# A change to a kernel

A Trainium2 kernel in raw Bass. Each change is traced through the code before it is run; then its result is given, and at the end why.

## The inputs

The reference program's inputs, by name, type and shape:

~~~text
x: float32 [6250, 128]
src: int32 [100000]
dst: int32 [100000]
edge_attr_128: float32 [100000, 128]
edge_type_16: int32 [100000]
edge_type_4: int32 [100000]
edge_weight: float32 [100000]
L0_gnn_Wq1: float32 [128, 128]
L0_gnn_bq1: float32 [128]
L0_gnn_Wk1: float32 [128, 128]
L0_gnn_bk1: float32 [128]
L0_gnn_Wv1: float32 [128, 128]
L0_gnn_bv1: float32 [128]
L0_gnn_We1: float32 [1, 128]
L0_gnn_Ws1: float32 [128, 128]
L0_gnn_bs1: float32 [128]
L0_gnn_Wq2: float32 [128, 128]
L0_gnn_bq2: float32 [128]
L0_gnn_Wk2: float32 [128, 128]
L0_gnn_bk2: float32 [128]
L0_gnn_Wv2: float32 [128, 128]
L0_gnn_bv2: float32 [128]
L0_gnn_We2: float32 [1, 128]
L0_gnn_Ws2: float32 [128, 128]
L0_gnn_bs2: float32 [128]
L1_gnn_W1: float32 [256, 256]
L1_gnn_b1: float32 [256]
L1_gnn_W2: float32 [256, 128]
L1_gnn_b2: float32 [128]
L1_gnn_ln_gamma: float32 [128]
L1_gnn_ln_beta: float32 [128]
L2_gnn_edge_embeddings: float32 [16, 32]
L2_gnn_basis_s: float32 [8, 288]
L2_gnn_coef_s: float32 [16, 8]
L2_gnn_b_s: float32 [16]
L2_gnn_basis_r: float32 [8, 288]
L2_gnn_coef_r: float32 [16, 8]
L2_gnn_b_r: float32 [16]
L3_gnn_W1: float32 [4, 128, 128]
L3_gnn_root1: float32 [128, 128]
L3_gnn_b1: float32 [128]
L3_gnn_W2: float32 [4, 128, 128]
L3_gnn_root2: float32 [128, 128]
L3_gnn_b2: float32 [128]
~~~

## The kernel

This version passes the check below. Parts that the changes do not touch are left out, as marked.

~~~python
from contextlib import ExitStack
import concourse.bass as bass
import numpy as np
from concourse import mybir
F32, BF16, I32 = mybir.dt.float32, mybir.dt.bfloat16, mybir.dt.int32
ALU, ACT, AX = mybir.AluOpType, mybir.ActivationFunctionType, mybir.AxisListType
P = 128
N, E, D = 6250, 100000, 128
H, C = 4, 32
R16, R4, RD, NBASIS = 16, 4, 32, 8
NW = -(-N // P)
NPAD = NW * P
# ... lines 13 to 16 left out
SB = -(-SLOTS // P)
# ... lines 18 to 20 left out
NCH = -(-SLOTS // CB)
NCH += NCH % 2
NPAIR = NCH // 2
assert NCH * CB <= SP and CB % 4 == 0
TC = -(-NTP // P)
G = 7
NG = NW // G
BIG = 1e30
NOWHERE = 1000000
KC = C + 1
KVW = D + H * KC
QW = H * KC
ACCW = D + 2 * H
EPS = 1e-5
# ... lines 35 to 41 stand in the diff
    def at(self, n):
        return self.base + n
def gnn_program(nc, a, out):
    ctx = ExitStack()
    signals = {}
    used = {}
    def signal(name):
        if name not in signals:
            signals[name] = Signal(ctx.enter_context(nc.semaphore(name)), 1 if name in FROM_ONE else 0)
        return signals[name]
    def stage_end(**counts):
        for name, n in counts.items():
            signals[name].base += n
    def dram(name, shape, dt):
        return nc.dram_tensor(name, shape, dt).ap()
    def chain(engine, sig, base=0):
        count = [0]
        def link(ins):
            count[0] += 1
            ins.then_inc(sig.sem, 1)
            engine.wait_ge(sig.sem, sig.at(base + count[0]))
        link.count = count
        return link
    kv_table = dram("kv_table", (NPAD, KVW), F32)
    v_steps = dram("v_steps", (P, NCH * CB * D), F32)
    skip_rows = dram("skip_rows", (P, NW * D), F32)
    agg_rows = dram("agg_rows", (P, NW * D), F32)
# ... lines 69 to 71 left out
    with ctx:
        def sb(stack, name, shape, dt=F32):
            used[name] = used.get(name, 0) + 1
            return stack.enter_context(nc.sbuf_tensor(f"{name}_{used[name]}", shape, dt))
        def pb(stack, name, shape, dt=F32):
            used[name] = used.get(name, 0) + 1
            return stack.enter_context(nc.psum_tensor(f"{name}_{used[name]}", shape, dt))
        x = sb(ctx, "x", [P, NW * D])
        ident = sb(ctx, "ident", [P, P])
# ... lines 81 to 98 left out
        def tables():
            done = ExitStack()
            with done:
# ... lines 102 to 108 left out
                last = sb(done, "last", [P, TC])
# ... lines 110 to 142 left out
                with nc.Block() as block:
                    @block.sync
                    def _(sp):
                        for name in FROM_ONE:
                            sp.sem_inc(signal(name).sem, 1)
# ... lines 148 to 152 left out
                        for to, of in loads:
                            sp.dma_start(to, of).then_inc(loaded.sem, 16)
                        sp.wait_ge(chained.sem, 100)
# ... lines 156 to 158 left out
                    def _(dve):
# ... lines 160 to 162 left out
                        dve.wait_ge(loaded.sem, 16 * 9)
# ... lines 164 to 169 left out
                        dve.wait_ge(turned.sem, 1)
# ... lines 171 to 175 left out
                        for h in range(2):
                            dve.tensor_copy(tile_row[:, h * half:(h + 1) * half], ps_row[0:1, h * 512:h * 512 + half])\
                               .then_inc(chained.sem, 1)
                            link.count[0] += 1
                        dve.wait_ge(chained.sem, link.count[0])
# ... lines 181 to 242 left out
                    def _(act_e):
                        for n, (_, to) in enumerate(to_turn):
                            act_e.wait_ge(turned.sem, n + 2)
                            at = n % 2 * 1024
                            act_e.copy(to[:, :].rearrange("e (p b) -> e b p", b=SB),
                                       ps_e[:, at:at + SP].rearrange("e (b p) -> e b p", b=SB)).then_inc(copied.sem, 1)
                    @block.gpsimd
                    def _(pool):
                        pool.wait_ge(idx_ready.sem, 1)
                        for b in range(SB):
                            at = bass.IndirectOffsetOnAxis(ap=tile_t_i[:, b:b + 1], axis=0)
                            pool.indirect_dma_start(pk[:, b, :, :].rearrange("p f e -> p (f e)"), None,
                                                    a["int_rows"], at).then_inc(gathered.sem, 16)
                            pool.indirect_dma_start(blocked(ew_t)[:, b, :], None, a["ew_rows"], at)\
                                .then_inc(gathered.sem, 16)
        def project(src, w_all, cols, load, n_loads, stores, window, group, n_links, first=None,
                    act_window=None, keep=None):
# ... lines 260 to 263 left out
                xg = sb(done, "xg", [P, G * D])
# ... lines 265 to 276 left out
                    def _(sp):
                        load(sp, loaded)
                        with sp.Fori(0, NG) as g:
                            sp.wait_ge(rows.sem, rows.at(g + 1))
                            for to, of in stores(g):
                                sp.dma_start(to, of).then_inc(stored.sem, 16)
                            sp.wait_ge(stored.sem, stored.at((g + 1) * (16 * n_stores)))
                            sp.sem_inc(rows_out.sem, 1)
# ... lines 285 to 306 left out
                    def _(pool):
                        with pool.Fori(0, NG) as g:
                            pool.wait_ge(turned.sem, turned.at(g))
                            pool.tensor_copy(xg[:, :], src[:, bass.ds(g * (G * D), G * D)]).then_inc(got.sem, 1)
# ... lines 311 to 363 left out
        def grouped(t):
            return t[:, :].rearrange("p (g c) -> p g c", g=G)
# ... lines 366 to 396 left out
                def group(dve, g, link):
                    link(dve.tensor_scalar(qx4[:, :, :, 0:C], sq3[:, :, D:2 * D].rearrange("p g (h c) -> p g h c", h=H),
                                           float(C) ** -0.5, None, ALU.mult))
                    link(dve.tensor_tensor(tmp4, qx4[:, :, :, 0:C],
                                           in_heads(we_b[:, :]).unsqueeze(1).to_broadcast([P, G, H, C]), ALU.mult))
                    link(dve.tensor_reduce(qx4[:, :, :, C], tmp4, AX.X, ALU.add))
                    split3(dve, link, qx, rest, parts)
# ... lines 404 to 410 left out
        def conv_scores(qsplit, alpha):
            done = ExitStack()
            with done:
# ... lines 414 to 433 left out
                GQ = CB // 4
# ... lines 435 to 451 left out
                    def _(sp):
                        with sp.Fori(0, NPAIR) as i:
                            for k in range(2):
                                sp.wait_ge(gathered[k].sem, gathered[k].at((i + 1) * (16 * CB)))
                                sp.dma_start(v_steps.rearrange("p (s c) -> p s c", c=D)[:, bass.ds((i * 2 + k) * CB, CB), :],
                                             kv4[:, k, :, 0:D]).then_inc(spilled[k].sem, 16)
                                sp.wait_ge(spilled[k].sem, spilled[k].at((i + 1) * 16))
                                sp.sem_inc(values_out[k].sem, 1)
# ... lines 460 to 512 left out
        def edge_softmax(score, lanes):
# ... lines 514 to 516 left out
            with done:
# ... lines 518 to 538 left out
                with nc.Block() as block:
# ... lines 540 to 565 left out
                    def _(dve):
                        count = [0]
                        def link(ins):
                            count[0] += 1
                            ins.then_inc(chained.sem, 1)
                            dve.wait_ge(chained.sem, chained.at(count[0]))
# ... lines 572 to 598 left out
                        def carries(back, cum):
# ... lines 600 to 603 left out
                            dve.sem_inc(ready.sem, 1)
                            dve.wait_ge(turned.sem, turned.at(2 * back + 1))
# ... lines 606 to 614 left out
                            dve.sem_inc(ready.sem, 1)
                            dve.wait_ge(turned.sem, turned.at(2 * back + 2))
# ... lines 617 to 644 left out
                        dve.sem_inc(ready.sem, 1)
                        edge_softmax.linked = count[0]
                    @block.scalar
                    def _(act_e):
                        act_e.wait_ge(ready.sem, ready.at(5))
                        for h in range(heads):
                            act_e.activation(a3[:, h, :], a3[:, h, :], ACT.Exp).then_inc(weighed.sem, 1)
                        for h in range(heads):
                            act_e.wait_ge(out_turned.sem, out_turned.at(h + 1))
                            act_e.copy(s3.rearrange("e (p b) h -> e b p h", b=SB)[:, :, :, h],
                                       ps_a[:, h % 2 * 1024:h % 2 * 1024 + SP].rearrange("e (b p) -> e b p", b=SB))\
                                 .then_inc(out_copied.sem, 1)
                stage_end(sm_turned_in=heads, sm_taken=heads, sm_chain=edge_softmax.linked, sm_turned=4,
                          sm_out_turned=heads, sm_out_copied=heads, sm_weighed=heads, sm_ready=5)
        def aggregate(acc, width, rhs, fill, scale=None, extra=None, extra_width=0, clear=True):
            done = ExitStack()
            with done:
                RING, AHEAD = 4, 3
                onehot = sb(done, "onehot", [P, RING * 2 * P])
                ps_s = pb(done, "ps_s", [P, RING * 512])
                hot, added, cleared = signal("ag_hot"), signal("ag_added"), signal("ag_cleared")
                read = (signal("ag_read0"), signal("ag_read1"))
                total = width + extra_width
                one = lambda m, j: onehot[:, (m % RING * 2 + j) * P:(m % RING * 2 + j + 1) * P]
                with nc.Block() as block:
                    filled = fill(block, read)
                    @block.tensor
                    def _(pe):
                        with pe.Fori(0, NPAIR) as i:
                            for n in range(2 * CP):
# ... lines 675 to 680 left out
                                pe.wait_ge(added.sem, added.at(i * (2 * CP) + max(n - RING + 1, 0)))
                                to = ps_s[:, n % RING * 512:n % RING * 512 + total]
# ... lines 683 to 686 left out
                                for j in range(2):
                                    last_mm = pe.matmul(to[:, 0:width], one(n, j), rhs(k, 2 * m + j),
                                                        start=(j == 0), stop=(j == 1))
                                last_mm.then_inc(read[k].sem, 1)
                    @block.vector
                    def _(dve):
                        def make_onehots(g, n):
                            for j in range(2):
                                cell = bass.ds(g * 2 + j, 1)
                                if scale is None:
                                    last = dve.tensor_scalar(one(n, j), iota_row[:, :], dloc_e[:, cell], None, ALU.is_equal)
                                else:
                                    last = dve.tensor_scalar(one(n, j), iota_row[:, :], dloc_e[:, cell], scale[:, cell],
                                                             ALU.is_equal, ALU.mult)
                            last.then_inc(hot.sem, 1)
                        for n in range(AHEAD):
                            make_onehots(n, n)
                        if clear:
                            dve.memset(acc[:, :], 0.0).then_inc(cleared.sem, 1)
                            dve.wait_ge(cleared.sem, cleared.at(1))
                        with dve.Fori(0, NPAIR) as i:
                            for n in range(2 * CP):
                                k, m = divmod(n, CP)
                                if m == 0:
                                    _, ws = nc.values_load_multi_w_load_instructions(
# ... lines 712 to 718 left out
                                dve.wait_ge(read[k].sem, read[k].at(i * CP + m + 1))
                                dve.wait_ge(added.sem, added.at(i * (2 * CP) + n))
                                at = acc[:, bass.ds(ws[m] * total, total)]
                                dve.tensor_tensor(at, at, ps_s[:, n % RING * 512:n % RING * 512 + total], ALU.add)\
                                   .then_inc(added.sem, 1)
# ... lines 724 to 730 stand in the diff
                pv = sb(done, "pv", [P, 2 * CB * ACCW])
                eb = sb(done, "eb", [P, 2 * CB * D]) if with_edges else None
                v_in, pv_made, e_in = ((signal(n + "0"), signal(n + "1")) for n in ("cs_v_in", "cs_pv_made", "cs_e_in"))
                vb4 = vb[:, :].rearrange("p (k s c) -> p k s c", k=2, s=CB)
                pv4 = pv[:, :].rearrange("p (k s c) -> p k s c", k=2, s=CB)
# ... lines 736 to 741 stand in the diff
                        with sp.Fori(0, NPAIR) as i:
                            for k in range(2):
                                sp.wait_ge(pv_made[k].sem, pv_made[k].at(i * per_pv))
                                sp.dma_start(vb4[:, k], v_steps.rearrange("p (s c) -> p s c", c=D)
                                             [:, bass.ds((i * 2 + k) * CB, CB), :]).then_inc(v_in[k].sem, 16)
                                if with_edges:
                                    sp.wait_ge(read[k].sem, read[k].at(i * CP))
                                    _, ts = nc.values_load_multi_w_load_instructions(
                                        pair_of[0:1, bass.ds((i * 2 + k) * CP, CP)],
                                        engines=(mybir.EngineType.SP,), min_val=0, max_val=NTP)
                                    for m in range(CP):
# ... lines 753 to 758 stand in the diff
                            for k in range(2):
                                pool.wait_ge(read[k].sem, read[k].at(i * CP))
                                pool.wait_ge(v_in[k].sem, v_in[k].at((i + 1) * 16))
                                chunk = bass.ds((i * 2 + k) * CB, CB)
# ... lines 763 to 767 left out
                                pool.tensor_tensor(pv4[:, k, :, D + H:ACCW], w3[:, chunk, :],
                                                   ew_e[:, chunk].unsqueeze(2).to_broadcast([P, CB, H]), ALU.mult)\
                                    .then_inc(pv_made[k].sem, 1)
                    return [(pv_made, per_pv)] + ([(e_in, 16 * CP)] if with_edges else [])
# ... lines 772 to 778 stand in the diff
            done = ExitStack()
            with done:
                we_b = sb(done, "we_b", [P, D])
                rec = sb(done, "rec", [P, NW * H])
                pe_ = sb(done, "pe_", [P, NW * H])
                loaded, chained, stored = signal("cf_loaded"), signal("cf_chain"), signal("cf_stored")
                acc3 = acc[:, :].rearrange("p (w c) -> p w c", w=NW)
                y3 = y[:, :].rearrange("p (w c) -> p w c", w=NW)
                rec3 = rec[:, :].rearrange("p (w h) -> p w h", h=H)
                pe3 = pe_[:, :].rearrange("p (w h) -> p w h", h=H)
                counts = {}
                with nc.Block() as block:
# ... lines 791 to 797 stand in the diff
                            sp.wait_ge(stored.sem, stored.at(16))
                    @block.vector
                    def _(dve):
                        link = chain(dve, chained)
# ... lines 802 to 808 stand in the diff
                            link(dve.tensor_tensor(to, to, part, ALU.add))
                            link(dve.tensor_tensor(part, pe3[:, :, h:h + 1].to_broadcast([P, NW, C]),
                                                   we_b[:, h * C:(h + 1) * C].unsqueeze(1).to_broadcast([P, NW, C]), ALU.mult))
                            link(dve.tensor_tensor(to, to, part, ALU.add))
# ... lines 813 to 862 stand in the diff
                b2_b = sb(done, "b2_b", [P, D])
                gamma_b = sb(done, "gamma_b", [P, D])
                beta_b = sb(done, "beta_b", [P, D])
# ... lines 866 to 886 stand in the diff
                                 (gamma_b[:, :], a["L1_gnn_ln_gamma"].partition_broadcast(P)),
# ... lines 888 to 904 stand in the diff
                                act_e.wait_ge(made.sem, made.at(g))
# ... lines 906 to 923 stand in the diff
                                j, half = divmod(n, 2)
                                for k in range(2):
                                    last_mm = pe.matmul(ps_h[:, n * 512:n * 512 + HALF],
                                                        w1[:, k * 2 * D + j * D:k * 2 * D + (j + 1) * D],
# ... lines 928 to 933 stand in the diff
                                for j in range(2):
# ... lines 935 to 960 stand in the diff
            done = ExitStack()
            with done:
                basis = sb(done, "basis", [NBASIS, 2 * (2 * D + RD)])
                coef = sb(done, "coef", [NBASIS, 2 * R16])
# ... lines 965 to 969 left out
                loaded, made, chained = signal("rw_loaded"), signal("rw_made"), signal("rw_chain")
                IN = 2 * D + RD
                with nc.Block() as block:
                    @block.sync
                    def _(sp):
                        loads = [(emb[:, :], a["edge_embeddings_t"])]
                        for n, k in enumerate("sr"):
                            loads += [(basis[:, n * IN:(n + 1) * IN], a[f"L2_gnn_basis_{k}"]),
                                      (coef[:, n * R16:(n + 1) * R16], a[f"coef_{k}_t"]),
                                      (bias_b[:, n * R16:(n + 1) * R16], a[f"L2_gnn_b_{k}"].partition_broadcast(P))]
                        for to, of in loads:
                            sp.dma_start(to, of).then_inc(loaded.sem, 16)
                    @block.tensor
                    def _(pe):
                        pe.wait_ge(loaded.sem, 16 * 7)
                        for n in range(2):
# ... lines 986 to 990 left out
                            last_mm = pe.matmul(ps_r[0:RD, n * R16:(n + 1) * R16], basis[:, n * IN + 2 * D:(n + 1) * IN], c,
                                                start=True, stop=True)
                        last_mm.then_inc(made.sem, 1)
                        pe.wait_ge(chained.sem, 3)
                        pe.matmul(ps_w[:, 256:256 + 2 * R16], ones[0:RD, :], prod[:, :], start=True, stop=True)\
                          .then_inc(made.sem, 1)
                    @block.vector
                    def _(dve):
                        link = chain(dve, chained)
                        dve.wait_ge(made.sem, 1)
                        link(dve.tensor_copy(wrel[:, :], ps_w[:, 0:4 * R16]))
                        for n in range(2):
                            link(dve.tensor_tensor(prod[:, n * R16:(n + 1) * R16], ps_r[0:RD, n * R16:(n + 1) * R16],
                                                   emb[:, :], ALU.mult))
                        dve.wait_ge(made.sem, 2)
                        link(dve.tensor_tensor(rel_b[:, :], ps_w[:, 256:256 + 2 * R16], bias_b[:, :], ALU.add))
        def relation_project(wrel, rel_b, dsplit, xnm):
            done = ExitStack()
            with done:
# ... lines 1010 to 1019 left out
                def group(dve, g, link):
                    split3(dve, link, d_out, rest, parts)
                    link(dve.tensor_copy(xnm[:, bass.ds(g * (G * 2 * R16), G * 2 * R16)], nm_out[:, :]))
# ... lines 1023 to 1028 left out
        def relation_scores(dsplit, score, typed):
            done = ExitStack()
            with done:
# ... lines 1032 to 1036 left out
                total = sb(done, "total", [P, CB])
# ... lines 1038 to 1047 left out
                with nc.Block() as block:
                    @block.gpsimd
                    def _(pool):
                        with pool.Fori(0, NPAIR) as i:
                            for k in range(2):
# ... lines 1053 to 1056 left out
                                pool.sem_inc(issuing.sem, 1)
# ... lines 1058 to 1063 left out
                    def _(act_e):
                        with act_e.Fori(0, NPAIR) as i:
                            for k in range(2):
                                act_e.wait_ge(st_made[k].sem, st_made[k].at(i))
                                act_e.dma_start(dl3[:, k, :], dloc_slots[0, bass.ds((i * 2 + k) * (CB * P), CB * P)]
                                                .partition_broadcast(P)).then_inc(dl_in[k].sem, 16)
                    @block.tensor
                    def _(pe):
                        with pe.Fori(0, NPAIR) as i:
                            for k in range(2):
                                pe.wait_ge(st_made[k].sem, st_made[k].at(i + 1))
                                pe.wait_ge(summed[k].sem, summed[k].at(i))
                                _, ws = nc.values_load_multi_w_load_instructions(
                                    window_of[0:1, bass.ds((i * 2 + k) * CP, CP)],
                                    engines=(mybir.EngineType.PE,), min_val=0, max_val=NW - 1)
                                for s in range(CB):
                                    for part in range(3):
                                        last_mm = pe.matmul(ps4[:, k, s * R16:(s + 1) * R16], st4[:, k, s, :],
                                                            dsplit[:, bass.ds(ws[s // 2] * (3 * R16) + part * R16, R16)],
                                                            start=(part == 0), stop=(part == 2))
                                last_mm.then_inc(de_made.sem, 1)
                    @block.vector
                    def _(dve):
                        dve.memset(score[:, NCH * CB:], 0.0)
                        L = 4
                        with dve.Fori(0, NPAIR) as i:
                            for k in range(2):
# ... lines 1091 to 1105 left out
                                dve.sem_inc(summed[k].sem, 1)
        def relation_sums(acc, weight, typed):
            done = ExitStack()
            with done:
                wb = sb(done, "wb", [P, 2 * CB * R16])
                made = (signal("rr_made0"), signal("rr_made1"))
                t3 = typed[:, :].rearrange("p (s r) -> p s r", r=R16)
                w4 = wb[:, :].rearrange("p (k s r) -> p k s r", k=2, s=CB)
                def fill(block, read):
                    @block.gpsimd
                    def _(pool):
                        with pool.Fori(0, NPAIR) as i:
                            for k in range(2):
                                chunk = bass.ds((i * 2 + k) * CB, CB)
                                pool.wait_ge(read[k].sem, read[k].at(i * CP))
                                pool.tensor_tensor(w4[:, k], t3[:, chunk, :], weight[:, chunk].unsqueeze(2)
                                                   .to_broadcast([P, CB, R16]), ALU.mult).then_inc(made[k].sem, 1)
                    return [(made, 1)]
                aggregate(acc, R16, lambda k, s: w4[:, k, s, :], fill)
        def relation_finish(acc, rel_b, xnm):
            done = ExitStack()
            with done:
                y = sb(done, "y", [P, NW * D])
# ... lines 1129 to 1137 stand in the diff
                with nc.Block() as block:
                    @block.vector
                    def _(dve):
                        link = chain(dve, chained)
                        link(dve.tensor_scalar(present[:, :], acc[:, :], 0.5, None, ALU.is_gt))
# ... lines 1143 to 1154 left out
                        dve.sem_inc(exp_needed.sem, 1)
                        dve.wait_ge(exp_ready.sem, 1)
                        link(dve.tensor_reduce(top[:, :], r3(rel), AX.X, ALU.add))
                        link(dve.reciprocal(top[:, :], top[:, :]))
                        link(dve.tensor_tensor(rel[:, :], rel[:, :], share[:, :], ALU.mult))
                        link(dve.tensor_tensor(r3(rel), r3(rel), over(top, R16), ALU.mult))
                        link(dve.tensor_reduce(top[:, :], r3(rel), AX.X, ALU.add))
# ... lines 1162 to 1174 stand in the diff
                w_all = sb(done, "w_all", [P, (R4 + 1) * D])
                b_b = sb(done, "b_b", [P, D])
                y_out = sb(done, "y_out", [P, G * R4 * D])
                root = sb(done, "root", [P, G * D])
                def load(sp, sig):
                    for r in range(R4):
                        sp.dma_start(w_all[:, r * D:(r + 1) * D], a[f"L3_gnn_W{layer}"][r]).then_inc(sig.sem, 16)
                    sp.dma_start(w_all[:, R4 * D:], a[f"L3_gnn_root{layer}"]).then_inc(sig.sem, 16)
                    sp.dma_start(b_b[:, :], a[f"L3_gnn_b{layer}"].partition_broadcast(P)).then_inc(sig.sem, 16)
# ... lines 1184 to 1187 left out
                def group(dve, g, link):
                    link(dve.tensor_copy(grouped_at(acc, g), grouped(root)))
# ... lines 1190 to 1193 left out
        def rgcn_sums(acc):
            done = ExitStack()
            with done:
# ... lines 1197 to 1202 left out
                def fill(block, read):
                    @block.gpsimd
                    def _(pool):
                        with pool.Fori(0, NPAIR) as i:
                            for k in range(2):
# ... lines 1208 to 1211 left out
                                pool.sem_inc(issuing.sem, 1)
# ... lines 1213 to 1220 left out
        def on_vector(emit):
            sig = signal("ov_chain")
            counts = {}
            with nc.Block() as block:
                @block.vector
                def _(dve):
                    link = chain(dve, sig)
                    emit(dve, link)
# ... lines 1229 to 1266 stand in the diff
        with ExitStack() as rel:
            rel_b = sb(rel, "rel_b", [P, 2 * R16])
            xnm = sb(rel, "xnm", [P, NW * 2 * R16])
            score = sb(rel, "score", [P, SP])
            acc = sb(rel, "acc", [P, NW * R16])
# ... lines 1272 to 1297 left out
        def _(sp):
            sp.dma_start(out[0:full * P, :].rearrange("(w p) c -> p w c", p=P),
                         x[:, 0:full * D].rearrange("p (w c) -> p w c", c=D)).then_inc(stored.sem, 16)
            sp.dma_start(out[full * P:N, :], x[0:N - full * P, full * D:(full + 1) * D]).then_inc(stored.sem, 16)
            sp.wait_ge(stored.sem, 32)
STOP = None
def kernel(**inputs):
# ... lines 1305 to 1317 left out
            "after": by_tile(np.concatenate([dst[1:], outside]), NOWHERE), "src": by_tile(inputs["src"], 0),
# ... lines 1319 to 1322 left out
    last = np.zeros(TC * P, np.int32)
# ... lines 1324 to 1352 left out
~~~

## The check

Each version is built for the chip and then run in the instruction-level simulator with its race detector on. The run must end, and the outputs must be finite and agree with the reference within bounds. A version can fail by a data race, a semaphore race, a deadlock, NaN or inf, wrong values, a read of memory that it has not written, or a refusal by the build. The simulator fills memory that was never written with NaN and refuses most reads of bytes that still belong to an earlier tile.

## Change 1, to the kernel above

~~~diff
--- before.py
+++ after.py
@@ -35,7 +35,7 @@
 INT_TABLES = ("dst", "before", "after", "src", "et16", "et4")
 FROM_ONE = ("np_turned", "np_made", "np_xt", "np_added", "np_out", "np_evacuated", "np_kept", "sc_summed0", "sc_summed1", "sc_qe_used", "sc_out0",
             "sc_out1", "sc_st0", "sc_st1", "rs_st0", "rs_st1", "ag_read0", "ag_read1", "ag_added", "cs_pv_made0", "cs_pv_made1", "ml_turned", "ml_hidden",
-            "ml_made", "ml_xt", "ml_silued", "ml_added", "rs_summed0", "rs_summed1", "rs_de_made")
+            "ml_made", "ml_xt", "ml_silued", "ml_added", "ml_normed", "rs_summed0", "rs_summed1", "rs_de_made")
 class Signal:
     def __init__(self, sem, base):
         self.sem, self.base = sem, base
@@ -724,7 +724,7 @@
                 steps = NCH * CP
                 stage_end(ag_hot=steps + AHEAD, ag_read0=NPAIR * CP, ag_read1=NPAIR * CP, ag_added=steps,
                           ag_cleared=1 if clear else 0)
-        def conv_sums(acc, weight, with_edges):
+        def conv_sums(acc, weight, with_edges, fetch):
             done = ExitStack()
             with done:
                 vb = sb(done, "vb", [P, 2 * CB * D])
@@ -736,6 +736,7 @@
                 eb4 = eb[:, :].rearrange("p (k s c) -> p k s c", k=2, s=CB) if with_edges else None
                 w3 = weight[:, :].rearrange("p (s h) -> p s h", h=H)
                 per_pv = 6
+                fetched = signal("cs_fetched")
                 def fill(block, read):
                     @block.sync
                     def _(sp):
@@ -753,6 +754,11 @@
                                         sp.dma_start(eb4[:, k, 2 * m:2 * m + 2, :],
                                                      a["edge_attr"][bass.ds(ts[m] * (2 * P), 2 * P), :]
                                                      .rearrange("(j e) c -> e j c", j=2)).then_inc(e_in[k].sem, 16)
+                    @block.scalar
+                    def _(act_e):
+                        for to, of in fetch:
+                            act_e.dma_start(to, of).then_inc(fetched.sem, 16)
+                        act_e.wait_ge(fetched.sem, fetched.at(16 * len(fetch)))
                     @block.gpsimd
                     def _(pool):
                         with pool.Fori(0, NPAIR) as i:
@@ -772,7 +778,7 @@
                 aggregate(acc, ACCW, lambda k, s: pv4[:, k, s, :], fill,
                           extra=(lambda k, s: eb4[:, k, s, :]) if with_edges else None, extra_width=D if with_edges else 0)
                 stage_end(cs_v_in0=16 * NPAIR, cs_v_in1=16 * NPAIR, cs_pv_made0=per_pv * NPAIR,
-                          cs_pv_made1=per_pv * NPAIR)
+                          cs_pv_made1=per_pv * NPAIR, cs_fetched=16 * len(fetch))
                 if with_edges:
                     stage_end(cs_e_in0=16 * CP * NPAIR, cs_e_in1=16 * CP * NPAIR)
         def conv_finish(acc, total, y, layer, residual):
@@ -791,7 +797,6 @@
                     @block.sync
                     def _(sp):
                         sp.dma_start(we_b[:, :], a[f"L0_gnn_We{layer}"][0, :].partition_broadcast(P)).then_inc(loaded.sem, 16)
-                        sp.dma_start(y[:, :], skip_rows).then_inc(loaded.sem, 16)
                         if total > ACCW:
                             sp.dma_start(agg_rows.rearrange("p (w c) -> p w c", w=NW), acc3[:, :, ACCW:total])\
                               .then_inc(stored.sem, 16)
@@ -802,7 +807,7 @@
                         link(dve.tensor_scalar(rec3, acc3[:, :, D:D + H], 1e-30, None, ALU.max))
                         link(dve.reciprocal(rec[:, :], rec[:, :]))
                         link(dve.tensor_tensor(pe3, acc3[:, :, D + H:ACCW], rec3, ALU.mult))
-                        dve.wait_ge(loaded.sem, loaded.at(32))
+                        dve.wait_ge(loaded.sem, loaded.at(16))
                         for h in range(H):
                             part, to = acc3[:, :, h * C:(h + 1) * C], y3[:, :, h * C:(h + 1) * C]
                             link(dve.tensor_tensor(part, part, rec3[:, :, h:h + 1].to_broadcast([P, NW, C]), ALU.mult))
@@ -813,50 +818,68 @@
                         if residual:
                             link(dve.tensor_tensor(y[:, :], y[:, :], x[:, :], ALU.add))
                         counts["chain"] = link.count[0]
-                stage_end(cf_loaded=32, cf_chain=counts["chain"], cf_stored=16 if total > ACCW else 0)
-        def norm_steps(dve, link, scratch, y, to, std_needed, std_ready):
-            sq, mean, var = scratch
-            y3, sq3, to3 = (t[:, :].rearrange("p (w c) -> p w c", w=NW) for t in (y, sq, to))
-            over = lambda t: t[:, :].unsqueeze(2).to_broadcast([P, NW, D])
-            link(dve.tensor_reduce(mean[:, :], y3, AX.X, ALU.add))
-            link(dve.tensor_scalar(mean[:, :], mean[:, :], 1.0 / D, None, ALU.mult))
-            link(dve.tensor_tensor(y3, y3, over(mean), ALU.subtract))
-            link(dve.tensor_tensor(sq3, y3, y3, ALU.mult))
-            link(dve.tensor_reduce(var[:, :], sq3, AX.X, ALU.add))
-            link(dve.tensor_scalar(var[:, :], var[:, :], 1.0 / D, EPS, ALU.mult, ALU.add))
+                stage_end(cf_loaded=16, cf_chain=counts["chain"], cf_stored=16 if total > ACCW else 0)
+        def norm_steps(dve, link, scratch, y, to, centred, squared):
+            _, mean, var, eps = scratch
+            link(dve.memset(eps[:, :], EPS))
+            for g in range(NG):
+                ws = slice(g * G, (g + 1) * G)
+                link(dve.tensor_reduce(mean[:, ws], y[:, g * G * D:(g + 1) * G * D].rearrange("p (w c) -> p w c", c=D),
+                                       AX.X, ALU.add))
+                link(dve.tensor_scalar(mean[:, ws], mean[:, ws], -1.0 / D, None, ALU.mult))
+                dve.sem_inc(centred.sem, 1)
+            for g in range(NG):
+                ws = slice(g * G, (g + 1) * G)
+                dve.wait_ge(squared.sem, squared.at(2 * (g + 1)))
+                link(dve.reciprocal(var[:, ws], var[:, ws]))
+                for w in range(g * G, (g + 1) * G):
+                    last = dve.tensor_scalar(to[:, w * D:(w + 1) * D], y[:, w * D:(w + 1) * D], mean[:, w:w + 1],
+                                             var[:, w:w + 1], ALU.add, ALU.mult)
+                link(last)
+        def norm_squares(act_e, scratch, y, centred, squared):
+            sq, mean, var, eps = scratch
+            for g in range(NG):
+                act_e.wait_ge(centred.sem, centred.at(g + 1))
+                for w in range(g * G, (g + 1) * G):
+                    last = act_e.activation(sq[:, w * D:(w + 1) * D], y[:, w * D:(w + 1) * D], ACT.Square,
+                                            bias=mean[:, w:w + 1], accum_out=var[:, w:w + 1])
+                last.then_inc(squared.sem, 1)
+                act_e.wait_ge(squared.sem, squared.at(2 * g + 1))
+                ws = slice(g * G, (g + 1) * G)
+                act_e.activation(var[:, ws], var[:, ws], ACT.Sqrt, bias=eps[:, :], scale=1.0 / D).then_inc(squared.sem, 1)
+        def norm_scratch(stack):
+            return (sb(stack, "ln_sq", [P, NW * D]), sb(stack, "ln_mean", [P, NW]), sb(stack, "ln_var", [P, NW]),
+                    sb(stack, "ln_eps", [P, 1]))
+        def norm_group(dve, link, y, sq, sums, squares, to, std_needed, std_ready, n):
+            over = lambda t: t[:, :].unsqueeze(2).to_broadcast([P, G, D])
+            link(dve.tensor_reduce(sums[:, :], y, AX.X, ALU.add))
+            link(dve.scalar_tensor_tensor(y, over(sums), -1.0 / D, y, ALU.mult, ALU.add))
+            link(dve.tensor_tensor(sq, y, y, ALU.mult))
+            link(dve.tensor_reduce(squares[:, :], sq, AX.X, ALU.add))
+            link(dve.tensor_scalar(squares[:, :], squares[:, :], 1.0 / D, EPS, ALU.mult, ALU.add))
             dve.sem_inc(std_needed.sem, 1)
-            dve.wait_ge(std_ready.sem, std_ready.at(norm_steps.count + 1))
-            norm_steps.count += 1
-            link(dve.reciprocal(var[:, :], var[:, :]))
-            link(dve.tensor_tensor(to3, y3, over(var), ALU.mult))
-        def norm_roots(act_e, scratch, n, std_needed, std_ready):
-            for i in range(n):
-                act_e.wait_ge(std_needed.sem, std_needed.at(i + 1))
-                act_e.activation(scratch[2][:, :], scratch[2][:, :], ACT.Sqrt).then_inc(std_ready.sem, 1)
-        def norm_scratch(stack):
-            return (sb(stack, "ln_sq", [P, NW * D]), sb(stack, "ln_mean", [P, NW]), sb(stack, "ln_var", [P, NW]))
+            dve.wait_ge(std_ready.sem, std_ready.at(n))
+            link(dve.reciprocal(squares[:, :], squares[:, :]))
+            link(dve.tensor_tensor(to, y, over(squares), ALU.mult))
         def layer_norm(y):
             done = ExitStack()
             with done:
                 scratch = norm_scratch(done)
-                chained, needed, ready = signal("ln_chain"), signal("ln_needed"), signal("ln_ready")
+                chained, centred, squared = signal("ln_chain"), signal("ln_centred"), signal("ln_squared")
                 counts = {}
-                norm_steps.count = 0
                 with nc.Block() as block:
                     @block.vector
                     def _(dve):
                         link = chain(dve, chained)
-                        norm_steps(dve, link, scratch, y, x, needed, ready)
+                        norm_steps(dve, link, scratch, y, x, centred, squared)
                         counts["chain"] = link.count[0]
                     @block.scalar
                     def _(act_e):
-                        norm_roots(act_e, scratch, 1, needed, ready)
-                stage_end(ln_chain=counts["chain"], ln_needed=1, ln_ready=1)
+                        norm_squares(act_e, scratch, y, centred, squared)
+                stage_end(ln_chain=counts["chain"], ln_centred=NG, ln_squared=2 * NG)
         def mlp_layer():
             done = ExitStack()
             with done:
-                agg = sb(done, "agg", [P, NW * D])
-                y = sb(done, "y", [P, NW * D])
                 w1 = sb(done, "w1", [P, 2 * 2 * D])
                 w2 = sb(done, "w2", [P, 2 * D])
                 b1 = sb(done, "b1", [P, 2])
@@ -866,21 +889,25 @@
                 xg = sb(done, "xg", [P, 2 * G * D])
                 xt = sb(done, "xt", [P, 2 * G * D])
                 ht = sb(done, "ht", [P, 2 * G * D])
-                scratch = norm_scratch(done)
+                base = sb(done, "base", [P, G * D])
+                y = sb(done, "y", [P, G * D])
+                sq = sb(done, "sq", [P, G * D])
+                sums, squares = sb(done, "sums", [P, G]), sb(done, "squares", [P, G])
                 ps_x = pb(done, "ps_x", [P, 1024])
                 ps_h = pb(done, "ps_h", [P, 4 * 512])
                 ps_y = pb(done, "ps_y", [P, 1024])
-                (loaded, got, turned, xt_ready, hidden, silued, made, added, chained, needed, ready) = (
-                    signal(n) for n in ("ml_loaded", "ml_got", "ml_turned", "ml_xt", "ml_hidden", "ml_silued",
-                                        "ml_made", "ml_added", "ml_chain", "ln_needed", "ln_ready"))
-                counts = {}
-                norm_steps.count = 0
+                (loaded, got_x, got_agg, turned, xt_ready, hidden, silued, made, added, chained, based, normed) = (
+                    signal(n) for n in ("ml_loaded", "ml_got_x", "ml_got_agg", "ml_turned", "ml_xt", "ml_hidden", "ml_silued",
+                                        "ml_made", "ml_added", "ml_chain", "ml_based", "ml_normed"))
+                needed, ready = signal("ln_needed"), signal("ln_ready")
                 GD = G * D
                 HALF = GD // 2
+                LINKS = 16
+                by_window = lambda t: t[:, :].unsqueeze(1).to_broadcast([P, G, D])
                 with nc.Block() as block:
                     @block.sync
                     def _(sp):
-                        loads = [(agg[:, :], agg_rows), (w1[:, 0:2 * D], a["L1_gnn_W1"][0:D, :]),
+                        loads = [(w1[:, 0:2 * D], a["L1_gnn_W1"][0:D, :]),
                                  (w1[:, 2 * D:4 * D], a["L1_gnn_W1"][D:2 * D, :]), (w2[:, 0:D], a["L1_gnn_W2"][0:D, :]),
                                  (w2[:, D:2 * D], a["L1_gnn_W2"][D:2 * D, :]), (b1[:, :], a["L1_gnn_b1"]),
                                  (b2_b[:, :], a["L1_gnn_b2"].partition_broadcast(P)),
@@ -888,17 +915,32 @@
                                  (beta_b[:, :], a["L1_gnn_ln_beta"].partition_broadcast(P))]
                         for to, of in loads:
                             sp.dma_start(to, of).then_inc(loaded.sem, 16)
+                        with sp.Fori(0, NG) as g:
+                            sp.wait_ge(turned.sem, turned.at(g * 2))
+                            sp.dma_start(xg[:, GD:2 * GD], agg_rows[:, bass.ds(g * GD, GD)]).then_inc(got_agg.sem, 16)
+                    @block.gpsimd
+                    def _(pool):
+                        pool.wait_ge(loaded.sem, 16 * 8)
+                        with pool.Fori(0, NG) as g:
+                            pool.wait_ge(turned.sem, turned.at(g * 2))
+                            pool.tensor_copy(xg[:, 0:GD], x[:, bass.ds(g * GD, GD)]).then_inc(got_x.sem, 1)
+                            pool.wait_ge(got_x.sem, got_x.at(g + 1))
+                            pool.wait_ge(normed.sem, normed.at(g))
+                            pool.tensor_tensor(grouped(base), xg[:, 0:GD].rearrange("p (g c) -> p g c", g=G),
+                                               by_window(beta_b), ALU.add).then_inc(based.sem, 1)
                     @block.scalar
                     def _(act_e):
-                        act_e.wait_ge(loaded.sem, 16 * 9)
-                        with act_e.Fori(0, NG) as g:
-                            act_e.wait_ge(turned.sem, turned.at(g * 2))
-                            for n, t in enumerate((x, agg)):
-                                act_e.copy(xg[:, n * GD:(n + 1) * GD], t[:, bass.ds(g * GD, GD)]).then_inc(got.sem, 1)
+                        act_e.wait_ge(loaded.sem, 16 * 8)
+                        def root(n):
+                            act_e.wait_ge(needed.sem, needed.at(n))
+                            act_e.activation(squares[:, :], squares[:, :], ACT.Sqrt).then_inc(ready.sem, 1)
+                        def group(g, roots_too):
                             for n in range(2):
                                 act_e.wait_ge(turned.sem, turned.at(g * 2 + n + 1))
                                 act_e.wait_ge(hidden.sem, hidden.at(g * 4))
                                 act_e.copy(xt[:, n * GD:(n + 1) * GD], ps_x[:, 0:GD]).then_inc(xt_ready.sem, 1)
+                            if roots_too:
+                                root(g * 2 - 1)
                             for n in range(4):
                                 j, half = divmod(n, 2)
                                 act_e.wait_ge(hidden.sem, hidden.at(g * 4 + n + 1))
@@ -906,18 +948,26 @@
                                 act_e.activation(ht[:, j * GD + half * HALF:j * GD + (half + 1) * HALF],
                                                  ps_h[:, n * 512:n * 512 + HALF], ACT.Silu, bias=b1[:, j:j + 1])\
                                      .then_inc(silued.sem, 1)
-                        norm_roots(act_e, scratch, 2, needed, ready)
+                            if roots_too:
+                                root(g * 2)
+                        group(0, False)
+                        with act_e.Fori(1, NG) as g:
+                            group(g, True)
+                        root(2 * NG - 1)
+                        root(2 * NG)
                     @block.tensor
                     def _(pe):
-                        pe.wait_ge(loaded.sem, 16 * 9)
-                        with pe.Fori(0, NG) as g:
-                            for n in range(2):
-                                pe.wait_ge(got.sem, got.at(g * 2 + n + 1))
-                                pe.wait_ge(xt_ready.sem, xt_ready.at(g * 2 + n))
-                                for j in range(G):
-                                    at = n * GD + j * D
-                                    last_mm = pe.transpose(ps_x[:, j * D:(j + 1) * D], xg[:, at:at + D], ident[:, :])
-                                last_mm.then_inc(turned.sem, 1)
+                        def turn(g, n):
+                            if n == 0:
+                                pe.wait_ge(got_x.sem, got_x.at(g + 1))
+                            else:
+                                pe.wait_ge(got_agg.sem, got_agg.at((g + 1) * 16))
+                            pe.wait_ge(xt_ready.sem, xt_ready.at(g * 2 + n))
+                            for j in range(G):
+                                at = n * GD + j * D
+                                last_mm = pe.transpose(ps_x[:, j * D:(j + 1) * D], xg[:, at:at + D], ident[:, :])
+                            last_mm.then_inc(turned.sem, 1)
+                        def products(g, more):
                             pe.wait_ge(xt_ready.sem, xt_ready.at(g * 2 + 2))
                             pe.wait_ge(silued.sem, silued.at(g * 4))
                             for n in range(4):
@@ -928,6 +978,8 @@
                                                         xt[:, k * GD + half * HALF:k * GD + (half + 1) * HALF],
                                                         start=(k == 0), stop=(k == 1))
                                 last_mm.then_inc(hidden.sem, 1)
+                            if more:
+                                turn(g + 1, 0)
                             pe.wait_ge(silued.sem, silued.at(g * 4 + 4))
                             pe.wait_ge(added.sem, added.at(g))
                             for w in range(G):
@@ -935,26 +987,33 @@
                                     last_mm = pe.matmul(ps_y[:, w * D:(w + 1) * D], ht[:, j * GD + w * D:j * GD + (w + 1) * D],
                                                         w2[:, j * D:(j + 1) * D], start=(j == 0), stop=(j == 1))
                             last_mm.then_inc(made.sem, 1)
+                            if more:
+                                turn(g + 1, 1)
+                        pe.wait_ge(loaded.sem, 16 * 8)
+                        for n in range(2):
+                            turn(0, n)
+                        with pe.Fori(0, NG - 1) as g:
+                            products(g, True)
+                        products(NG - 1, False)
                     @block.vector
                     def _(dve):
-                        dve.wait_ge(loaded.sem, 16 * 9)
+                        dve.wait_ge(loaded.sem, 16 * 8)
                         with dve.Fori(0, NG) as g:
+                            link = chain(dve, chained, g * LINKS)
                             dve.wait_ge(made.sem, made.at(g + 1))
-                            dve.tensor_tensor(grouped_at(y, g), ps_y[:, 0:GD].rearrange("p (g c) -> p g c", g=G),
-                                              b2_b[:, :].unsqueeze(1).to_broadcast([P, G, D]), ALU.add)\
-                               .then_inc(added.sem, 1)
-                        dve.wait_ge(added.sem, added.at(NG))
-                        link = chain(dve, chained)
-                        norm_steps(dve, link, scratch, y, y, needed, ready)
-                        y3 = y[:, :].rearrange("p (w c) -> p w c", w=NW)
-                        every = lambda t: t[:, :].unsqueeze(1).to_broadcast([P, NW, D])
-                        link(dve.tensor_tensor(y3, y3, every(gamma_b), ALU.mult))
-                        link(dve.tensor_tensor(y3, y3, every(beta_b), ALU.add))
-                        link(dve.tensor_tensor(y[:, :], y[:, :], x[:, :], ALU.add))
-                        link(dve.tensor_tensor(y[:, :], y[:, :], x[:, :], ALU.add))
-                        norm_steps(dve, link, scratch, y, x, needed, ready)
-                        counts["chain"] = link.count[0]
-                stage_end(ml_loaded=0, ln_needed=2, ln_ready=2)
+                            dve.tensor_tensor(grouped(y), ps_y[:, 0:GD].rearrange("p (g c) -> p g c", g=G),
+                                              by_window(b2_b), ALU.add).then_inc(added.sem, 1)
+                            dve.wait_ge(added.sem, added.at(g + 1))
+                            norm_group(dve, link, grouped(y), grouped(sq), sums, squares, grouped(y), needed, ready, g * 2 + 1)
+                            link(dve.tensor_tensor(grouped(y), grouped(y), by_window(gamma_b), ALU.mult))
+                            dve.wait_ge(based.sem, based.at(g + 1))
+                            dve.tensor_tensor(y[:, :], y[:, :], base[:, :], ALU.add).then_inc(normed.sem, 1)
+                            dve.wait_ge(normed.sem, normed.at(g + 1))
+                            link(dve.tensor_tensor(y[:, :], y[:, :], x[:, bass.ds(g * GD, GD)], ALU.add))
+                            norm_group(dve, link, grouped(y), grouped(sq), sums, squares, grouped_at(x, g), needed, ready,
+                                       g * 2 + 2)
+                            assert link.count[0] == LINKS
+                stage_end(ln_needed=2 * NG, ln_ready=2 * NG)
         def grouped_at(t, g):
             return t[:, bass.ds(g * (G * D), G * D)].rearrange("p (g c) -> p g c", g=G)
         def relation_weights(wrel, rel_b):
@@ -1129,9 +1188,8 @@
                 scratch = norm_scratch(done)
                 share, present, rel, tmp = (sb(done, n, [P, NW * R16]) for n in ("share", "present", "rel", "tmp"))
                 top = sb(done, "top", [P, NW])
-                chained, needed, ready = signal("rf_chain"), signal("ln_needed"), signal("ln_ready")
+                chained, centred, squared = signal("rf_chain"), signal("ln_centred"), signal("ln_squared")
                 exp_needed, exp_ready = signal("rf_exp_needed"), signal("rf_exp_ready")
-                norm_steps.count = 0
                 xnm3 = xnm[:, :].rearrange("p (w c) -> p w c", w=NW)
                 r3 = lambda t: t[:, :].rearrange("p (w r) -> p w r", w=NW)
                 over = lambda t, n: t[:, :].unsqueeze(2).to_broadcast([P, NW, n])
@@ -1162,13 +1220,13 @@
                         link(dve.tensor_scalar(top[:, :], top[:, :], 2.0, None, ALU.add))
                         link(dve.tensor_tensor(y[:, :].rearrange("p (w c) -> p w c", w=NW),
                                                x[:, :].rearrange("p (w c) -> p w c", w=NW), over(top, D), ALU.mult))
-                        norm_steps(dve, link, scratch, y, x, needed, ready)
+                        norm_steps(dve, link, scratch, y, x, centred, squared)
                     @block.scalar
                     def _(act_e):
                         act_e.wait_ge(exp_needed.sem, 1)
                         act_e.activation(rel[:, :], rel[:, :], ACT.Exp).then_inc(exp_ready.sem, 1)
-                        norm_roots(act_e, scratch, 1, needed, ready)
-                stage_end(ln_needed=1, ln_ready=1)
+                        norm_squares(act_e, scratch, y, centred, squared)
+                stage_end(ln_centred=NG, ln_squared=2 * NG)
         def rgcn_project(src, layer, acc):
             done = ExitStack()
             with done:
@@ -1229,38 +1287,24 @@
                     counts["n"] = link.count[0]
             stage_end(ov_chain=counts["n"])
         tables()
-        h_rows = dram("h_rows", (P, NW * D), F32)
         if STOP == "T": return finish(nc, ctx, signal, x, out)
-        def copy_rows(to, of):
-            moved = signal("h_moved")
-            with nc.Block() as block:
-                @block.sync
-                def _(sp):
-                    sp.dma_start(to, of).then_inc(moved.sem, 16)
-                    sp.wait_ge(moved.sem, moved.at(16))
-            stage_end(h_moved=16)
         for layer in (1, 2):
             total = ACCW + (D if layer == 1 else 0)
             with ExitStack() as conv:
                 alpha = sb(conv, "alpha", [P, SP * H])
                 with ExitStack() as scoring:
                     qsplit = sb(scoring, "qsplit", [P, NW * 3 * QW], BF16)
-                    if layer == 1:
-                        conv_project(x, layer, qsplit)
-                    else:
-                        with ExitStack() as hidden:
-                            h1 = sb(hidden, "h1", [P, NW * D])
-                            copy_rows(h1[:, :], h_rows)
-                            conv_project(h1, layer, qsplit)
+                    conv_project(x, layer, qsplit)
                     conv_scores(qsplit, alpha)
                 edge_softmax(alpha, H)
                 acc = sb(conv, "acc", [P, NW * total])
-                conv_sums(acc, alpha, with_edges=layer == 1)
-                y = sb(conv, "y", [P, NW * D])
-                conv_finish(acc, total, y, layer, residual=layer == 2)
                 if layer == 1:
-                    copy_rows(h_rows, y[:, :])
+                    conv_sums(acc, alpha, True, [(x[:, :], skip_rows)])
+                    conv_finish(acc, total, x, layer, residual=False)
                 else:
+                    y = sb(conv, "y", [P, NW * D])
+                    conv_sums(acc, alpha, False, [(y[:, :], skip_rows), (x[:, :], a["x"])])
+                    conv_finish(acc, total, y, layer, residual=True)
                     layer_norm(y)
         if STOP == "L0": return finish(nc, ctx, signal, x, out)
         mlp_layer()
~~~

### Trace

1. The diff, hunk by hunk.
- `FROM_ONE` gains `ml_normed`.
- `conv_sums` gains `fetch`, semaphore `cs_fetched`, and a ScalarE stream of DMAs. Its `stage_end` adds `16 * len(fetch)`.
- `conv_finish` loses the `skip_rows` load. Its count drops from 32 to 16.
- `norm_steps`/`norm_squares` replace `norm_roots`: seven groups of windows, semaphores `centred` and `squared`, tiles `ln_sq`, `ln_mean`, `ln_var`, `ln_eps`.
- `norm_group` is new, over [P, G, D]. `layer_norm` uses the new pair.
- `mlp_layer` drops `agg`, the full `y` and the scratch; it adds `base`, small `y`, `sq`, `sums`, `squares`. SP streams `agg_rows`, Pool copies x and forms `base`, ScalarE roots sit inside its loop, and PE turns one group ahead.
- `relation_finish` uses the new norm pair.
- The driver loses `h_rows` and `copy_rows`; layer 1 lives in `x`, and layer 2 refetches `a["x"]`.

2. Does the new start value fit? `tables()` does `sp.sem_inc(signal(name).sem, 1)` for every name in `FROM_ONE`, and `signal` gives those base 1. Pool's first `normed.at(0)` is 1, already met. DVE's first wait is 2, after its own increment. This closes.

3. `cs_fetched`. Layer 1 has one DMA, base 0, wait 16, then base 16. Layer 2 has two DMAs and waits 16 + 32 = 48. That is the full total of all DMAs, the value at which the Trainium skill's DMA page says all data landed. `cf_loaded` has one DMA and waits base + 16, and `stage_end` adds 16; closed.

4. Is `x` free when `(x[:, :], skip_rows)` lands? The last reader in layer 1 is `conv_project(x, ...)`, an earlier stage. Scores, softmax and the aggregate lines printed read other tiles. `skip_rows` is stored by that projection, whose SP waits `stored`. The ScalarE wait ends the stream before the block closes, as in the removed `copy_rows`, and `conv_finish` then adds into `x`. Layer 1 has `residual=False`, so the overwritten features are not needed there.

5. Layer 2: `conv_project(x, ...)` reads the layer 1 result directly, which is what h1 held. `conv_sums` then refills `x` from `a["x"]` and `y` from `skip_rows`. The residual `y + x` then uses the original features. The layout of `a["x"]` and the first load of `x` are among the omitted lines, so they carry no finding.

6. Space. `y` (6272 floats, 25,088 bytes) now overlaps the layer 2 `vb` and `pv`. Layer 2 has no `eb` and its `acc` is 49·136·4 = 26,656 bytes, against 49·264·4 = 51,744 in layer 1. The smaller `acc` alone offsets 25,088 almost exactly (difference 25,088), so layer 2 with `y` does not exceed layer 1, which also holds `eb`. MLP shrinks. Closed.

7. `norm_steps`, g=0: memset of `eps`, reduce and scale of `mean[:, 0:7]`, each linked with a wait, then `centred` 1. ScalarE waits `centred.at(1)`, runs seven Squares with bias −mean, and accumulates into `var[:, 0..6]`. The last one increments `squared` to 1; ScalarE waits for it, and Sqrt makes it 2. DVE waits 2. For g=3 the values are 7 then 8, and DVE waits 8; for g=6 they are 13 and 14, and DVE waits 14. Base moves by 7 and 14.

8. Only the seventh Square increments. Are the first six done? The skill's PSUM page calls ScalarE's queue strict FIFO, and the six write earlier columns. `squared.at(2g+1)` is followed by Sqrt on the same engine, which reads columns whose producers precede the signalled one by up to seven full instructions. `make_onehots` uses the same form on another engine, which proves nothing for this one. What remains is a small doubt. How `then_inc` attaches with `accum_out` is a builder matter; small doubt also.

9. Values: sqrt(sum/D + eps) with `bias=eps`, `scale=1/D`, then reciprocal, then (y − mean)·r. This equals the old norm. `to` is x and the input is y in both callers, so DVE writing x does not disturb ScalarE reading y. `sq` is written only by ScalarE. DVE's first pass writes later `mean` columns while ScalarE reads earlier ones: disjoint.

10. MLP loads: w1 twice, w2 twice, b1, b2, gamma, beta make eight, and all waits are 16·8. The `norm_group` links are 5 + 2 = 7; twice 14, plus gamma and x gives 16 = `LINKS`. Group g starts at 16g.

11. `xg`. Pool and SP wait `turned.at(2g)`: both transposes of group g−1 have finished. At g=0 that is the base; at g=3 six turns; at g=6 twelve. PE waits `got_x` g+1 and `got_agg` 16(g+1), and SP cannot issue the next DMA until PE has consumed the previous one, so two never share the count in flight.

12. Pool's own hazards: `tensor_tensor` reads the copy after `got_x.at(g+1)`. Does the next `tensor_copy` overwrite `xg` while that `tensor_tensor` still reads? No semaphore orders `based` before it. The GPSIMD page says each core serves its own 16 partitions and starts instruction N+1 after finishing its share of N; both instructions are elementwise on the same partitions, so each core reads before it writes. Sound on the chip; the detector's treatment is the residual risk.

13. `base`: Pool waits `normed.at(g)`, after DVE read group g−1. DVE waits `based.at(g+1)`. `x` group g is written by DVE only after Pool's copy, through got_x, turned, hidden and made. Result: y·gamma + (x + beta) + x, as before.

14. Does the PE/ScalarE/DVE/Pool ring deadlock? PE: turns 1, 2; four products; turn(1,0) needs got_x 2, and Pool passed base(0) with normed at its start value. Then silued 4, made 1, and turn(1,1). ScalarE group 1 copies `xt` twice, then root(1) needs DVE's first norm of group 0, which needs only made 1. Silus follow, then root(2). PE turn(2,0) needs Pool past base(1), thus normed 1, thus root(1), which precedes those silus and needs nothing later. Middle g=3: root(5) serves DVE group 2, whose made 3 precedes turn(3,1). Last: root(11), root(12) in group 6, then root(13), root(14); DVE asks 13 and 14. No cycle.

15. PSUM: `ps_x` 2 banks, `ps_h` 4, `ps_y` 2, total 8. Turning ahead writes `ps_x` after `xt_ready.at(2g+n)`, so ScalarE has finished reading. `xt` is rewritten after `hidden.at(4g)`, `ht` after `made.at(g)`, `ps_h` after `silued.at(4g)`, `ps_y` after `added.at(g)`. Each closes. Pool touches no PSUM.

16. `squares` alternates: DVE's link wait, `needed`, root, `ready`, reciprocal. Numbers 2g+1 and 2g+2 match root(2g−1), root(2g) shifted by one group. `scalar_tensor_tensor` gives sums·(−1/D) + y, in place at equal addresses with both inputs starting at partition 0.

17. Weighing: no printed line shows a fault. The riskiest new access is Pool's `tensor_copy` over `xg[:, 0:GD]`, closed against PE by `pool.wait_ge(turned.sem, turned.at(g * 2))` and against Pool's own read by each core's order. Remaining doubts are the accumulator signalling and the unseen layout of `a["x"]`. The forecast is that the version passes.

Verdict before the run: it passes the check (chance of passing: 80 in 100).

### Result

The version failed with a data race.

~~~text
RaceCondition: Single-core race (core 0)
WRITE(xg_3) without proper synchronization with prior op READ(xg_3) which is Pool instruction #2432, but this WRITE is only synchronized with Pool instructions through #2431.
Prior Instruction I-6382 :  PL TensorTensor wait:S[ml_normed]>=R[Pool_tmp_6378] out=[dt.float32@base_1_set:[[896, 128], [1, 896]]] in=[dt.float32@xg_3_set:[[1792, 128], [1, 896]], dt.float32@beta_b_1_set:[[128, 128], [0, 7], [1, 128]]] op=AluOpType.add  update:S[ml_based]++1
Current Instruction I-6371 :  PL TensorCopy out=[dt.float32@xg_3_set:[[1792, 128], [1, 896]]] in=[dt.float32@x_1_set:R[Pool_tmp_6376][[6272, 128], [1, 896]]]  update:S[ml_got_x]++1
~~~

## Trying a fix

Step 12 names this pair and calls it sound, but the check rejects it. The prior operation, I-6382 and Pool instruction #2432, is the `tensor_tensor` reading `xg[:, 0:GD]` into `base`. The current one, I-6371, is the next pass's `tensor_copy`, ordered with Pool only through #2431, likely the previous copy that `got_x.at(g + 1)` covers. Before copy g come `turned.at(g * 2)`, which proves PE's reads finished, and no wait on `based`. The change's new Pool `tensor_tensor` on `xg` set this off. A repair must order read g-1 before copy g. `based` already counts that read, so one wait on `based.at(g)` in front of the copy suffices. In `project`, the printed Pool body only writes `xg`, so the slip does not recur there.

~~~diff
--- before.py
+++ after.py
@@ -924,4 +924,5 @@
                         with pool.Fori(0, NG) as g:
                             pool.wait_ge(turned.sem, turned.at(g * 2))
+                            pool.wait_ge(based.sem, based.at(g))
                             pool.tensor_copy(xg[:, 0:GD], x[:, bass.ds(g * GD, GD)]).then_inc(got_x.sem, 1)
                             pool.wait_ge(got_x.sem, got_x.at(g + 1))
~~~

`ml_based` starts at 0 and rises once per group. The wait is 0 at g=0, 3 at g=3 and 6 at g=6, each time exactly the number of earlier Pool reads, so the copy follows them all. The awaited additions stand earlier in Pool's own stream, so no new deadlock cycle arises, and no tile or count changes. The remaining risk is a second fault in parts not reached yet, such as the accumulator signalling in `norm_squares`. Chance of passing: 86 in 100.

The patched version passed the check.

The run confirms that waiting for `based.at(g)` before the copy removes the reported race, and that no second fault shows in the check; the patched version was not run on a chip. The patch cures the fault as the check defines it, by real order. It gives up only the chance for copy g to start before the addition of group g-1 completes. The printed lines show no other place to mend.

## Why change 1 failed

The deciding rule is the message's: under this check, Pool program order does not order a read before a later Pool write; a wait or an explicit drain must. Before the change ScalarE filled `xg` and PE alone read it, so `turned.at(g * 2)` covered every read.

On a chip, the GPSIMD page has each core start N+1 after finishing its share of N. Both instructions start at partition 0 and cover 128 partitions, so the same core reads and then rewrites its own 16. By that page only the checker objects; no chip run is shown.

The trace in hindsight. Step 12 asked the right question and established "No semaphore orders `based` before it". It then closed with "Sound on the chip; the detector's treatment is the residual risk". The check includes the race detector, so that fact should have decided the forecast. Step 17 repeated the error with "each core's order", and left the detector out of its remaining doubts. The printed lines gave a warning: the same loop waits `got_x.at(g + 1)` between its own two Pool instructions. Waits between instructions of one engine are often required in raw Bass.

Step 8 miscounts: the first Square precedes the signalled seventh by six instructions, not seven. Its doubt about the single increment after seven Squares is not touched by the repair, and the patched version has the same lines. The simulator did not object there; that settles nothing about the chip.

To carry over. When a Pool loop gains a second reader of a staging buffer, check that the next overwrite is ordered after that reader too, by a wait on its own semaphore or on one that can rise only after it, or by an explicit drain, and not only after the other engine that consumes the buffer. Under this detector Pool program order alone does not count, even where the per-core order on the chip would protect the bytes.
